# A change to a kernel

A Trainium2 kernel in raw Bass. Each change is traced through the code before it is run; then its result is given, and at the end why.

## The inputs

From the reference program:

~~~python
kernel_name = 'mk_prb_d1_jaxref_r4_11364c'
_drawn_inputs = setup_inputs
def setup_inputs(seed: int=0):
    np.random.seed(seed)
    _w = jnp.asarray
    def _L0_attn_setup():
        import jax, jax.numpy as jnp
        import numpy as np
        DIM = 256
        HEADS = 16
        HEAD_DIM = DIM // HEADS
        B, S = (4, 1024)
        key = jax.random.key(seed)
        ks = jax.random.split(key, 8)
        sc = 1.0 / np.sqrt(DIM)
        return {'x': jax.random.normal(ks[0], (B, S, DIM), dtype=jnp.float32), 'Wq': jax.random.normal(ks[1], (DIM, DIM), dtype=jnp.float32) * sc, 'Wk': jax.random.normal(ks[2], (DIM, DIM), dtype=jnp.float32) * sc, 'Wv': jax.random.normal(ks[3], (DIM, DIM), dtype=jnp.float32) * sc, 'Wp': jax.random.normal(ks[4], (DIM, DIM), dtype=jnp.float32) * sc, 'bp': jnp.zeros((DIM,), dtype=jnp.float32), 'conv_w': jax.random.normal(ks[5], (DIM, 3), dtype=jnp.float32) * (1.0 / np.sqrt(3.0)), 'conv_b': jnp.zeros((DIM,), dtype=jnp.float32)}
    _L0_attn_in = _L0_attn_setup()
    def _L0_ffn_setup():
        import jax, jax.numpy as jnp
        import numpy as np
        DIM = 256
        HIDDEN = 768
        SCALE = 1.0 / 127.0
        def _dequant(w_int, dtype):
            return w_int.astype(dtype) * jnp.asarray(SCALE, dtype)
        key = jax.random.key(seed)
        k_x, k_g, k_u, k_d = jax.random.split(key, 4)
        x = jax.random.normal(k_x, (4, 512, DIM), dtype=jnp.float32)
        w_gate = jax.random.randint(k_g, (HIDDEN, DIM), -127, 128, dtype=jnp.int32)
        w_up = jax.random.randint(k_u, (HIDDEN, DIM), -127, 128, dtype=jnp.int32)
        w_down = jax.random.randint(k_d, (DIM, HIDDEN), -127, 128, dtype=jnp.int32)
        return {'x': x, 'w_gate': w_gate, 'w_up': w_up, 'w_down': w_down}
    _L0_ffn_in = _L0_ffn_setup()
    _d = {'L0_attn_x': _L0_attn_in['x'], 'L0_attn_Wq': _L0_attn_in['Wq'], 'L0_attn_Wk': _L0_attn_in['Wk'], 'L0_attn_Wv': _L0_attn_in['Wv'], 'L0_attn_Wp': _L0_attn_in['Wp'], 'L0_attn_bp': _L0_attn_in['bp'], 'L0_attn_conv_w': _L0_attn_in['conv_w'], 'L0_attn_conv_b': _L0_attn_in['conv_b'], 'L0_ffn_w_gate': _L0_ffn_in['w_gate'], 'L0_ffn_w_up': _L0_ffn_in['w_up'], 'L0_ffn_w_down': _L0_ffn_in['w_down']}
    _x0 = _d['L0_attn_x']
    _d['L0_attn_x'] = jax.random.normal(jax.random.fold_in(jax.random.key(seed), 1), (8, 1024, 256), dtype=_x0.dtype)
    del _x0
    return _d
def setup_inputs(seed=0):
    import zlib
    import numpy as np
    out = dict(_drawn_inputs(seed))
    spreads = {'L0_attn_bp': (0.0, 2.0), 'L0_attn_conv_b': (0.0, 2.0)}
    factors = {'L0_attn_Wq': 64.0,
     'L0_attn_Wk': 64.0,
     'L0_attn_Wv': 64.0,
     'L0_attn_Wp': 8.0,
     'L0_attn_conv_w': 8.0}
    for name, (base, spread) in spreads.items():
        noise = np.random.default_rng([zlib.crc32(name.encode()), seed]).standard_normal(out[name].shape)
        drawn = base * np.exp(spread * noise) if base else spread * noise
        out[name] = jnp.asarray(drawn.astype(out[name].dtype))
    for name, factor in factors.items():
        out[name] = (out[name] * factor).astype(out[name].dtype)
    return out
~~~

## The kernel

This version passes the check below. Parts that the changes do not touch are left out, as marked.

~~~python
from contextlib import ExitStack
import concourse.bass as bass
from concourse import mybir
ALU = mybir.AluOpType
ACT = mybir.ActivationFunctionType
AX = mybir.AxisListType
F32 = mybir.dt.float32
F16 = mybir.dt.float16
I32 = mybir.dt.int32
P = 128
CHUNK = 512
TILES = CHUNK // P
PAIR = 2 * P
BANK = 512
HEADS = 16
EPS = 1e-5
FFN_SCALE = 1.0 / 127.0
EXPONENT = 0x7F800000
EXACT_INT = 2048.0
X_UP = 2.0 ** 10
W_UP = 2.0 ** 14
H_DOWN = 2.0 ** -20
TINY = 2.0 ** -96
WARM_UP = 14
D_BY_ACT = 4
X_SPLIT = 4
FIRST_X_SPLIT = 3
Y_SPLIT = (2, 3)
Y_PROJECT = 4
def build(nc, x, wqT, wkT, wvT, wpT, bp, conv_w, conv_b, wgT, wuT, wdT, out):
    NB, S, D = x.shape
    HID = wgT.shape[1]
    KT = D // P
    J = HID // P
    HPB = HEADS // KT
    HD = D // HEADS
    CB = S // CHUNK
    GROUP = 32
    G = P // GROUP
    DEN_TOKENS = CHUNK // 2
    VW = GROUP + 1
# ... lines 42 to 44 left out
    def at(b, c, per_step, k):
        return b * (CB * per_step) + (c * per_step + k)
    def side_of(b):
        return 1 if isinstance(b, int) and b == NB - 1 else 0
    with ExitStack() as ctx:
        def sb(name, shape, dt=F32):
            return ctx.enter_context(nc.sbuf_tensor(name, shape, dt))
        def sem(name):
            return ctx.enter_context(nc.semaphore(name))
        names = ["q", "k", "v", "p"]
        w_raw = {n: sb(f"w{n}_raw", [P, KT, D]) for n in names}
# ... lines 56 to 63 left out
        cb_raw = sb("cb_raw", [P, KT])
        cw = sb("cw", [P, KT, 3])
        cb = sb("cb", [P, KT])
        bp_sb = sb("bp_sb", [P, D])
        ident = sb("ident", [P, P])
        head_mask = sb("head_mask", [P, P])
        half = sb("half", [P, TILES])
        GROUPS = [["k", "v", "q"], ["g", "u"], ["d", "cw", "cb", "p"]]
        COL = {n: i for i, n in enumerate(sum(GROUPS, []))}
        maxima = sb("maxima", [P, len(COL)])
        over_all = sb("over_all", [P, len(COL)])
        group_max = sb("group_max", [len(COL), len(GROUPS)])
        spread = sb("spread", [len(COL), len(GROUPS), len(COL)])
# ... lines 77 to 82 left out
        def col(of, name):
            return of[:, COL[name]:COL[name] + 1]
        def group(of, g):
            return of[:, COL[GROUPS[g][0]]:COL[GROUPS[g][-1]] + 1]
# ... lines 87 to 107 left out
        q_neg = sb("q_neg", [P, KT, CHUNK])
        q_exp = sb("q_exp", [P, KT, CHUNK])
        q_relu = sb("q_relu", [P, KT, CHUNK])
        q_sb = sb("q_sb", [P, CB, KT, CHUNK])
        first_acc = sb("first_acc", [P, KT, VW])
        whole_acc = sb("whole_acc", [P, KT, VW])
        state = sb("state", [P, 2, KT, P])
        key_sums = sb("key_sums", [P, 2, KT, GROUP])
        den = sb("den", [P, DEN_TOKENS])
        rden = sb("rden", [P, CB, DEN_TOKENS])
        over_den = sb("over_den", [P, CB, KT, CHUNK])
        first_q_relu = over_den[:, 1, :, :]
        local = sb("local", [P, KT, S])
# ... lines 121 to 128 left out
        out_sb = sb("out_sb", [P, CB, TILES, D])
        ps = ctx.enter_context(nc.psum_tensor("ps", [P, 8, BANK], F32))
        def gate_bank(j):
            return 2 * ((j + 1) % 2)
        STATE = 6
        DEN = 7
        NUM = [4, 5]
        MAX_BANK = [7, STATE, 7]
        SPREAD_COL = 2 * P
        FIRST_TURNED = [6, 5]
        FIRST_Q = 4
        WP = [4, 5]
        DOWN = [gate_bank(J - 2), 7]
        LAST_DEN = [STATE, 7]
        LAST_NUM = [[6, 7], [2, 3]]
        LAST_WP = [[0, 1], [6, 7]]
        LAST_DOWN = [4, 5]
        def halves(bank):
            return ps[:, bank, :].rearrange("p (k n) -> p k n", k=2)
        w_in = {n: sem(f"w{n}_loaded") for n in ["q", "k", "v", "p", "g", "u", "d"]}
        small_in = sem("small_loaded")
        consts = sem("consts_made")
# ... lines 151 to 174 left out
        xb_summed = [sem(f"xb{c}_summed") for c in range(CB)]
        xn_h_ready, xn_l_ready = sem("xn_h_ready"), sem("xn_l_ready")
        turns_due = sem("turns_due")
        xh_turned, xl_turned, xT_ready = sem("xh_turned"), sem("xl_turned"), sem("xT_ready")
        kv_done, k_parts, v_ready, k_ready = sem("kv_done"), sem("k_parts"), sem("v_ready"), sem("k_ready")
        acc_done, state_ready = sem("acc_done"), sem("state_ready")
        acc_kept = sem("acc_kept")
        q_done, q_parts, q_ready = sem("q_done"), sem("q_parts"), sem("q_ready")
        k_flipped, q_flipped, q_read = sem("k_flipped"), sem("q_flipped"), sem("q_read")
        den_done, den_kept, den_inv = sem("den_done"), sem("den_kept"), sem("den_inv")
        den_spread = [sem(f"den{c}_spread") for c in range(CB)]
        q_divided, num_done = sem("q_divided"), sem("num_done")
        y_ready, yh_ready, yl_ready = sem("y_ready"), sem("yh_ready"), sem("yl_ready")
        wp_done, out_ready = sem("wp_done"), sem("out_ready")
        gu_done, silu_ready, hid_ready = sem("gu_done"), sem("silu_ready"), sem("hid_ready")
        hh_ready, hl_ready, down_done, res_ready = sem("hh_ready"), sem("hl_ready"), sem("down_done"), sem("res_ready")
        tap_scaled = sem("tap_scaled")
        mid_tap, left_tap, conv_done = sem("mid_tap"), sem("left_tap"), sem("conv_done")
# ... lines 193 to 204 left out
        def _(sp):
            def load_weights(n, w, raw):
                sp.dma_start(raw, w.rearrange("(k p) n -> p k n", p=P)).then_inc(w_in[n], 16)
            def ffn_rows(n, w):
                return ffn_raw[n][:, :].rearrange("p (k n) -> p k n", n=w.shape[1])
            def turn(b, c, pairs, slot):
                for tokens, channels, ready, turned in pairs:
                    sp.wait_ge(ready, at(b, c, 2, 0))
                    sp.sem_inc(turns_due, 1)
                    sp.dma_start_transpose(slot(channels).rearrange("p i k t -> p (i k) t"),
                                           tokens[:, :, :].rearrange("p i d -> p (i d)")).then_inc(turned, 16)
            def turn_x(b, c):
                turn(b, c, [(xn_h, xh, xn_h_ready, xh_turned), (xn_l, xl, xn_l_ready, xl_turned)],
                     lambda channels: channels[:, c, :, :, :])
            sp.dma_start(x_in[:, 0, 0:2, :], x_v[0][:, 0:2, :]).then_inc(first_x[0], 16)
            load_weights("q", wqT, w_raw["q"][:, :, :])
            load_weights("g", wgT, ffn_rows("g", wgT))
            load_weights("u", wuT, ffn_rows("u", wuT))
            sp.dma_start(x_in[:, 1, :, :], x_v[1]).then_inc(x_loaded[1], 16)
            load_weights("d", wdT, ffn_rows("d", wdT))
            load_weights("p", wpT, w_raw["p"][:, :, :])
            sp.dma_start(cw_raw[:, :, :], conv_w.rearrange("(k p) t -> p k t", p=P)).then_inc(small_in, 16)
            sp.dma_start(cb_raw[:, :], conv_b.rearrange("(k p) -> p k", p=P),
                         allow_slow_non_contiguous=True).then_inc(small_in, 16)
            sp.dma_start(bp_sb[:, :], bp.rearrange("(o n) -> o n", o=1).broadcast_to([P, D])).then_inc(bias_in, 16)
            def fill_bias(c):
                sp.dma_start(xb[:, c, :, :],
                             bp_sb[:, :].unsqueeze(1).broadcast_to([P, TILES, D])).then_inc(xb_filled[c], 16)
            sp.wait_ge(bias_in, 16)
            for c in range(CB):
                fill_bias(c)
            def spread_den(b, c):
                sp.wait_ge(den_inv, at(b, c, 1, 1))
                for k in range(KT):
                    for h in range(2):
                        rows = slice((2 * k + h) * GROUP, (2 * k + h) * GROUP + HPB)
                        sp.dma_start(over_den[:, c, k, h * DEN_TOKENS:(h + 1) * DEN_TOKENS],
                                     rden[rows, c, :].unsqueeze(1).broadcast_to([HPB, HD, DEN_TOKENS])
                                     ).then_inc(den_spread[c], 16)
            def store(b, c):
                sp.wait_ge(out_ready, at(b, c, 2, 2))
                sp.dma_start(out_v[b * CB + c], out_sb[:, c, :, :]).then_inc(out_stored[c], 16)
            def store_pair(b, c, p):
                tiles = slice(2 * p, 2 * p + 2)
                sp.wait_ge(out_ready, at(b, c, 2, p + 1))
                sp.dma_start(out_v[b * CB + c][:, tiles, :], out_sb[:, c, tiles, :]).then_inc(out_stored[c], 16)
            def step(b, c, attend, ahead):
                if attend:
                    spread_den(b - 1, c)
                if not ahead:
                    spread_den(b, 0)
                    spread_den(b, 1)
                if not (isinstance(b, int) and b == NB - 1):
                    sp.wait_ge(xn_ready, at(b, c, 2, 2))
                    if isinstance(b, int) and b == 0 and c == 0:
                        sp.wait_ge(first_normed, 1)
                    sp.dma_start(x_in[:, c, :, :], x_v[CB * b + (c + CB)]).then_inc(x_loaded[c], 16)
                if ahead:
                    turn_x(*((b, 1) if c == 0 else (b + 1, 0)))
                if attend:
                    store(b - 1, c)
                if not (isinstance(b, int) and b == NB - 1):
                    sp.wait_ge(res_ready, at(b, c, 2, 2))
                    fill_bias(c)
# ... lines 269 to 277 left out
            def add_x(b, c):
                pool.wait_ge(xb_filled[c], b * 16 + 16)
                pool.sem_inc(sums_due, 1)
                pool.dma_start(xb[:, c, :, :], x_v[CB * b + c], accum_op=ALU.add).then_inc(xb_summed[c], 16)
            def normalise(c, i):
                return nc.gpsimd.tensor_scalar(xn[:, i, :], x_in[:, c, i, :], neg_mean[:, c, i:i + 1],
                                               rstd[:, c, i:i + 1], ALU.add, ALU.mult)
# ... lines 285 to 356 left out
            def first_keys(p):
                pool.wait_ge(k_parts, p + 1)
                nc.gpsimd.tensor_tensor(k_sb[:, 2 * p:2 * p + 2, :], k_exp[:, p, :, :], k_relu[:, p, :, :],
                                        ALU.add).then_inc(k_ready, 1)
            def first_middle_taps():
                pool.wait_ge(taps_made, 2)
                pool.sem_inc(norms_due, 1)
                pool.wait_ge(xT_ready, 1)
                for k in range(KT):
                    nc.gpsimd.tensor_scalar(local[:, k, 0:CHUNK], xT[:, 0, k, 1:1 + CHUNK], cw[:, k, 1:2],
                                            cb[:, k:k + 1], ALU.mult, ALU.add).then_inc(mid_tap, 1)
# ... lines 368 to 371 left out
            def step(b, c, attend, ahead):
                if ahead:
                    nb, ncx = (b, 1) if c == 0 else (b + 1, 0)
                    layernorm(nb, ncx)
                    if isinstance(b, int) and b == 0 and c == 0:
                        first_keys(1)
                        for p in range(2):
                            if p == 1:
                                pool.wait_ge(max_spread[2], 1)
                                pool.sem_inc(norms_due, 1)
                            pool.wait_ge(xn_h_ready, p + 1)
                            tiles = slice(2 * p, 2 * p + 2)
                            nc.gpsimd.tensor_tensor(xn_l[:, tiles, :], xn[:, tiles, :], xn_h[:, tiles, :],
                                                    ALU.subtract).then_inc(xn_l_ready, 1)
                        pool.wait_ge(scaled[2], 1)
                        pool.sem_inc(norms_due, 1)
                        nc.gpsimd.tensor_scalar(d_w[0][:, D_BY_ACT:J, :],
                                                ffn_raw["d"][:, D_BY_ACT * D:J * D].rearrange("p (k n) -> p k n", n=D),
                                                col(scale_up, "d"), None, ALU.mult).then_inc(d_hi, 1)
                        add_x(0, 0)
                    add_x(nb, ncx)
                    if isinstance(b, int) and b == 0 and c == 0:
                        pool.wait_ge(kv_lo, 2)
                    put_xT(nb, ncx)
                if isinstance(b, int) and b == 0 and c == 0:
                    first_middle_taps()
# ... lines 398 to 410 left out
        def _(act):
            def x_high(b, c, pairs=(0, 1)):
                for p in pairs:
                    act.wait_ge(xn_ready, at(b, c, 2, p + 1))
                    if p == 0 and not (isinstance(b, int) and b == 0):
                        act.wait_ge(xh_turned, at(b, c, 16, -16))
                    tiles = slice(2 * p, 2 * p + 2)
                    nc.scalar.activation(xn_h[:, tiles, :], xn[:, tiles, :], ACT.Copy).then_inc(xn_h_ready, 1)
# ... lines 419 to 422 left out
            def high(dst, src, name, done):
                g = [name in names for names in GROUPS].index(True)
                act.wait_ge(scaled[g], 1)
                nc.scalar.activation(dst, src, ACT.Copy, scale=col(scale_up, name)).then_inc(done, 1)
            for p in range(2):
                act.wait_ge(first_turned, p + 1)
                nc.scalar.activation(xT[:, 0, :, 1 + p * PAIR:1 + (p + 1) * PAIR], halves(FIRST_TURNED[p]),
                                     ACT.Copy).then_inc(first_xT, 1)
            act.wait_ge(first_xT, 2)
            nc.scalar.activation(xh[:, 0, :, :, :], xT[:, 0, :, 1:1 + CHUNK].rearrange("p k (i t) -> p i k t", i=TILES),
                                 ACT.Copy).then_inc(first_xh, 1)
            def middle_tap(b, c, k):
                if k == 0:
                    if isinstance(b, int) and b == 0:
                        act.wait_ge(taps_made, 2)
                    else:
                        act.wait_ge(y_ready, at(b - 1, c, 2, 2))
                nc.scalar.activation(local[:, k, c * CHUNK:(c + 1) * CHUNK], xT[:, c, k, 1:1 + CHUNK],
                                     ACT.Identity, scale=cw[:, k, 1:2], bias=cb[:, k:k + 1]).then_inc(mid_tap, 1)
            def outer_tap(side, k):
                if side == 0 and k == 0:
                    act.wait_ge(k_ready, NB * CB * 2)
                nc.scalar.activation(tap_part[side][:, k, :], xT[:, 1, k, 2 * side:2 * side + CHUNK], ACT.Copy,
                                     scale=cw[:, k, 2 * side:2 * side + 1]).then_inc(tap_scaled, 1)
            def y_high(b, c, p):
                cols = slice(p * PAIR, (p + 1) * PAIR)
                act.wait_ge(y_ready, at(b, c, 2, p + 1))
                nc.scalar.activation(yh[:, :, cols], y[:, :, cols], ACT.Copy).then_inc(yh_ready, 1)
            def step(b, c, attend, ahead):
                past = not (isinstance(b, int) and b == 0 and c == 0)
                def key_parts(p):
                    bank = 2 * p
                    act.wait_ge(kv_done, at(b, c, 2, p + 1))
                    if past:
                        act.wait_ge(k_ready, at(b, c - 1, 2, p + 1))
                    nc.scalar.activation(k_neg[:, p, :, :], ps[:, bank:bank + 2, 0:D], ACT.Relu,
                                         scale=k_flip if past else -1.0 / X_UP).then_inc(k_flipped, 1)
# ... lines 460 to 463 left out
                    if past:
                        act.wait_ge(acc_done, at(b, c - 1, 2, p + 1))
                    elif p == 0:
                        act.wait_ge(ones_made, 3)
                    for i in range(2):
                        ins = nc.scalar.activation(v_sb[:, 2 * p + i, :, 0:GROUP],
# ... lines 470 to 485 left out
                def silu(j):
                    act.wait_ge(gu_done, at(b, c, J, j + 1))
                    if past or j >= 2:
                        act.wait_ge(hid_ready, at(b, c, J, j - 1))
                    nc.scalar.activation(act_g[:, j % 2, :], ps[:, gate_bank(j), :], ACT.Silu,
                                         scale=silu_in).then_inc(silu_ready, 1)
                def hidden_high(j):
                    act.wait_ge(hid_ready, at(b, c, J, j + 1))
                    if past and j == 0:
                        act.wait_ge(down_done, at(b, c - 1, 2, 2))
                    nc.scalar.activation(hh[:, j, :], hid[:, j % 2, :], ACT.Copy).then_inc(hh_ready, 1)
# ... lines 497 to 557 left out
        def _(dve):
# ... lines 559 to 589 left out
            def x_low(b, c, p):
                dve.wait_ge(xn_h_ready, at(b, c, 2, p - 1))
                if p == 0:
                    dve.wait_ge(xl_turned, at(b, c, 16, -16))
                tiles = slice(2 * p, 2 * p + 2)
                nc.vector.tensor_tensor(xn_l[:, tiles, :], xn[:, tiles, :], xn_h[:, tiles, :],
                                        ALU.subtract).then_inc(xn_l_ready, 1)
            ops = [0]
            def scale_op(ins):
                ops[0] += 1
                ins.then_inc(small_op, 1)
                dve.wait_ge(small_op, ops[0])
            def across(g):
                n = len(GROUPS[g])
                dve.wait_ge(max_turned[g], 1)
                nc.vector.tensor_reduce(group_max[0:n, g:g + 1], ps[0:n, MAX_BANK[g], 0:P], AX.X, ALU.max).then_inc(max_found[g], 1)
                dve.wait_ge(max_found[g], 1)
                nc.vector.tensor_scalar(spread[0:n, g, 0:n], ident[0:n, 0:n], group_max[0:n, g:g + 1], None,
                                        ALU.mult).then_inc(max_spread[g], 1)
            def powers(g):
# ... lines 610 to 616 left out
                scale_op(nc.vector.tensor_scalar(up, up, W_UP, None, ALU.mult))
            def maximum(n, src, dims):
                g = [n in names for names in GROUPS].index(True)
                nc.vector.tensor_reduce(col(maxima, n), src, dims, ALU.max,
                                        apply_absolute_value=True).then_inc(maxed[g], 1)
            def weight_maximum(n):
                dve.wait_ge(w_in[n], 16)
                if n in w_raw:
                    maximum(n, w_raw[n][:, :, :], AX.XY)
                else:
                    maximum(n, ffn_raw[n][:, :], AX.X)
            def low(dst, src, name, hi, halved, n, done):
                dve.wait_ge(halved, n)
                nc.vector.scalar_tensor_tensor(out=dst, in0=src, scalar=col(scale_up, name), in1=hi, op0=ALU.mult,
                                               op1=ALU.subtract).then_inc(done, 1)
            def ffn_blocks(n, k):
                return ffn_raw[n][:, :].rearrange("p (k n) -> p k n", k=k)
            def gate_up_high(n, w, src):
                nc.vector.tensor_scalar(w, src, col(scale_up, n), None, ALU.mult).then_inc(gate_up_hi, 1)
            def feature_scales(n, flip, down):
                nc.vector.tensor_scalar(flip, col(power, n), -1.0 / (X_UP * W_UP), None, ALU.mult)
                return nc.vector.tensor_scalar(down, col(power, n), 1.0 / (X_UP * W_UP), None, ALU.mult)
# ... lines 639 to 654 left out
            def gate_up_scales():
                powers(1)
                nc.vector.tensor_scalar(silu_in, col(power, "g"), FFN_SCALE / (X_UP * W_UP), None, ALU.mult)
                nc.vector.tensor_scalar(h_mul, col(scale_up, "g"), H_DOWN / W_UP, None, ALU.mult).then_inc(scaled[1], 1)
                scale_op(nc.vector.tensor_scalar(wide[:, 0:2], group(over_all, 1), EXACT_INT, None, ALU.is_gt))
                nc.vector.tensor_reduce(gate_up_wide[:, :], wide[:, 0:2], AX.X, ALU.max).then_inc(gate_up_seen, 1)
            def gate_up_low_halves():
                dve.wait_ge(gate_up_seen, 1)
                with dve.If(dve.value_load(gate_up_wide[0:1, 0:1].bitcast(I32))):
                    for n, w in (("g", g_w), ("u", u_w)):
                        low(w[1][:, :, :], ffn_blocks(n, KT), n, w[0][:, :, :], gate_up_hi, 3, gate_up_lo)
            def late_maxima():
                weight_maximum("p")
                dve.wait_ge(small_in, 32)
                maximum("cw", cw_raw[:, :, :], AX.XY)
                maximum("cb", cb_raw[:, :], AX.X)
            def down_scales():
                powers(2)
                scale_op(nc.vector.scalar_tensor_tensor(out=part_d, in0=col(power, "g"),
                                                        scalar=FFN_SCALE ** 2 / (H_DOWN * X_UP * W_UP * W_UP),
                                                        in1=col(power, "u"), op0=ALU.mult, op1=ALU.mult))
                nc.vector.tensor_scalar(wide[:, 2:3], col(over_all, "d"), EXACT_INT, None,
                                        ALU.is_gt).then_inc(down_seen, 1)
                nc.vector.tensor_tensor(f_down, part_d, col(power, "d"), ALU.mult).then_inc(scaled[2], 1)
            def down_low_half():
                dve.wait_ge(down_seen, 1)
                with dve.If(dve.value_load(wide[0:1, 2:3].bitcast(I32))):
                    low(d_w[1][:, :, :], ffn_blocks("d", J), "d", d_w[0][:, :, :], d_hi, 2, d_lo)
            def projection_scales():
                nc.vector.scalar_tensor_tensor(out=y_down, in0=col(power, "p"), scalar=2 * W_UP ** -2, in1=part_b,
                                               op0=ALU.mult, op1=ALU.mult)
            def attention_scales():
# ... lines 687 to 693 left out
                scale_op(nc.vector.tensor_scalar(y_up, part_c, W_UP / 2, None, ALU.mult))
                nc.vector.tensor_tensor(cb[:, :], cb_raw[:, :], y_up.broadcast_to([P, KT]), ALU.mult).then_inc(taps_made, 1)
                nc.vector.scalar_tensor_tensor(out=cw[:, :, :], in0=cw_raw[:, :, :], scalar=1.0 / X_UP,
                                               in1=y_up.unsqueeze(2).broadcast_to([P, KT, 3]), op0=ALU.mult,
# ... lines 698 to 700 left out
            def divide_one(b, c, bank):
                dve.wait_ge(den_done, at(b, c, 1, 1))
                if not (isinstance(b, int) and b == 0 and c == 0):
                    dve.wait_ge(den_inv, at(b, c, 1, 0))
                nc.vector.tensor_scalar(den[:, :], ps[:, bank, 0:DEN_TOKENS], 1e-6, None, ALU.max).then_inc(den_kept, 1)
                if not (isinstance(b, int) and b == 0):
                    dve.wait_ge(den_spread[c], b * 64)
                dve.wait_ge(den_kept, at(b, c, 1, 1))
                nc.vector.reciprocal(rden[:, c, :], den[:, :]).then_inc(den_inv, 1)
            def divide_q(b, c):
                dve.wait_ge(den_spread[c], b * 64 + 64)
                nc.vector.tensor_tensor(q_sb[:, c, :, :], q_sb[:, c, :, :], over_den[:, c, :, :],
                                        ALU.mult).then_inc(q_divided, 1)
            def put_y(b, c, p, banks):
                cols = slice(p * PAIR, (p + 1) * PAIR)
                dve.wait_ge(num_done, at(b, c, 1, 1))
                if p == 0:
                    dve.wait_ge(conv_done, at(b, c, KT, KT))
                if not (isinstance(b, int) and b == 0 and c == 0):
                    dve.wait_ge(yl_ready, at(b, c, 2, p - 1))
                    dve.wait_ge(wp_done, at(b, c, 2, p - 1))
                both = ps[:, banks[0]:banks[1] + 1, cols]
                nc.vector.scalar_tensor_tensor(out=y[:, :, cols], in0=both, scalar=attn_to_y,
                                               in1=local[:, :, c * CHUNK + p * PAIR:c * CHUNK + (p + 1) * PAIR],
                                               op0=ALU.mult, op1=ALU.add).then_inc(y_ready, 1)
            def y_low(b, c, p):
                cols = slice(p * PAIR, (p + 1) * PAIR)
                dve.wait_ge(yh_ready, at(b, c, 2, p + 1))
                nc.vector.tensor_tensor(yl[:, :, cols], y[:, :, cols], yh[:, :, cols],
                                        ALU.subtract).then_inc(yl_ready, 1)
            def output(b, c, p, banks):
                dve.wait_ge(wp_done, at(b, c, 2, p + 1))
                dve.wait_ge(res_ready, at(b, c, 2, p + 1))
                if not (isinstance(b, int) and b == 0):
                    dve.wait_ge(out_stored[c], b * 16)
                nc.vector.scalar_tensor_tensor(out=out_sb[:, c, 2 * p:2 * p + 2, :], in0=halves(banks[p]),
                                               scalar=y_down, in1=res[:, c, 2 * p:2 * p + 2, :],
                                               op0=ALU.mult, op1=ALU.add).then_inc(out_ready, 1)
            def last_output(banks):
                dve.wait_ge(wp_done, NB * CB * 2)
                dve.wait_ge(res_ready, NB * CB * 2)
                dve.wait_ge(out_stored[1], (NB - 1) * 16)
                for i in range(2):
                    nc.vector.scalar_tensor_tensor(out=out_sb[:, 1, 2 + i, :], in0=ps[:, banks[1], i * D:(i + 1) * D],
                                                   scalar=y_down, in1=res[:, 1, 2 + i, :],
                                                   op0=ALU.mult, op1=ALU.add).then_inc(out_ready, 1)
            def tap(b, c, k, side):
                done, before = (left_tap, mid_tap) if side == 0 else (conv_done, left_tap)
                dve.wait_ge(before, at(b, c, KT, k + 1))
                here = local[:, k, c * CHUNK:(c + 1) * CHUNK]
                nc.vector.scalar_tensor_tensor(out=here, in0=xT[:, c, k, side:side + CHUNK],
                                               scalar=cw[:, k, side:side + 1], in1=here,
                                               op0=ALU.mult, op1=ALU.add).then_inc(done, 1)
            def step(b, c, attend, ahead):
# ... lines 755 to 758 left out
                def put_k(p):
                    dve.wait_ge(k_parts, at(b, c, 2, p + 1))
                    if past:
                        dve.wait_ge(acc_done, at(b, c - 1, 2, p + 1))
                    nc.vector.tensor_tensor(k_sb[:, 2 * p:2 * p + 2, :], k_exp[:, p, :, :], k_relu[:, p, :, :],
                                            ALU.add).then_inc(k_ready, 1)
                def relu_q():
                    dve.wait_ge(q_flipped, at(b, c, 1, 1))
                    if past and not (isinstance(b, int) and b == 0):
                        dve.wait_ge(q_ready, at(b, c - 1, 1, 1))
                    bank = 0 if past else FIRST_Q
                    nc.vector.tensor_scalar(q_relu[:, :, :], ps[:, bank:bank + 2, :], q_down, 0.0, ALU.mult,
                                            ALU.max).then_inc(q_read, 1)
                def put_first_q():
                    dve.wait_ge(q_parts, 1)
                    dve.wait_ge(q_read, 1)
                    nc.vector.tensor_tensor(q_sb[:, 0, :, :], q_sb[:, 0, :, :], first_q_relu,
                                            ALU.add).then_inc(q_ready, 1)
                def put_q(b, c):
                    dve.wait_ge(q_parts, at(b, c, 1, 1))
                    dve.wait_ge(q_read, at(b, c, 1, 1))
                    nc.vector.tensor_tensor(q_sb[:, c, :, :], q_exp[:, :, :], q_relu[:, :, :],
                                            ALU.add).then_inc(q_ready, 1)
                def put_state():
                    dve.wait_ge(acc_done, at(b, c, 2, 2))
                    acc = ps[:, STATE, 0:KT * VW].rearrange("p (k n) -> p k n", k=KT)
                    if c == 0:
                        nc.vector.tensor_copy(first_acc[:, :, :], acc).then_inc(acc_kept, 1)
                        return
                    if isinstance(b, int) and b == 0:
                        dve.wait_ge(consts, 7)
                        dve.wait_ge(ones_made, 4)
                    dve.wait_ge(acc_kept, at(b, c, 1, 0))
                    nc.vector.tensor_tensor(whole_acc[:, :, :], first_acc[:, :, :], acc, ALU.add).then_inc(acc_kept, 1)
                    dve.wait_ge(acc_kept, at(b, c, 1, 1))
                    nc.vector.tensor_tensor(
                        state[:, side_of(b), :, :].rearrange("p k (g n) -> p k g n", n=GROUP),
                        whole_acc[:, :, 0:GROUP].unsqueeze(2).broadcast_to([P, KT, G, GROUP]),
                        head_mask[:, :].rearrange("p (g n) -> p g n", n=GROUP).unsqueeze(1)
                        .broadcast_to([P, KT, G, GROUP]), ALU.mult)
                    nc.vector.tensor_tensor(key_sums[:, side_of(b), :, 0:HPB],
                                            whole_acc[:, :, GROUP:VW].broadcast_to([P, KT, HPB]),
                                            head_mask[:, 0:P:HD].unsqueeze(1).broadcast_to([P, KT, HPB]),
                                            ALU.mult).then_inc(state_ready, 1)
                def hidden(j):
                    dve.wait_ge(silu_ready, at(b, c, J, j + 1))
                    if past or j >= 2:
                        dve.wait_ge(hl_ready, at(b, c, J, j - 1))
                    nc.vector.scalar_tensor_tensor(out=hid[:, j % 2, :], in0=act_g[:, j % 2, :], scalar=h_mul,
                                                   in1=ps[:, gate_bank(j) + 1, :], op0=ALU.mult,
                                                   op1=ALU.mult).then_inc(hid_ready, 1)
                def hidden_low(j):
                    dve.wait_ge(hh_ready, at(b, c, J, j + 1))
                    nc.vector.tensor_tensor(hl[:, j, :], hid[:, j % 2, :], hh[:, j, :],
                                            ALU.subtract).then_inc(hl_ready, 1)
                def put_res(p, banks):
                    dve.wait_ge(down_done, at(b, c, 2, p + 1))
                    dve.wait_ge(xb_summed[c], b * 16 + 16)
# ... lines 817 to 942 left out
        def _(pe):
            def tiles_of(bank):
                return ps[:, bank, :].rearrange("p (i t) -> p i t", i=TILES)
            TERMS = [(0, 0), (1, 0), (0, 1)]
            def three(dst, stat, mov):
                for n, (s, m) in enumerate(TERMS):
                    for k in range(KT):
                        ins = nc.tensor.matmul(dst, stat(s, k), mov(m, k), start=(n == 0 and k == 0),
                                               stop=(n == len(TERMS) - 1 and k == KT - 1))
                return ins
            pe.wait_ge(consts, 7)
            def warm(n):
                for _ in range(n):
                    nc.tensor.matmul(ps[:, 3, 0:P], ident[:, :], ident[:, :], start=True, stop=True)
            def turn_maxima(g):
                pe.wait_ge(maxed[g], len(GROUPS[g]))
                if g == 2:
                    pe.wait_ge(scaled[0], 1)
                nc.tensor.transpose(ps[0:len(GROUPS[g]), MAX_BANK[g], 0:P], group(maxima, g),
                                    ident[:, :]).then_inc(max_turned[g], 1)
            def spread_maxima(g):
                n = len(GROUPS[g])
                pe.wait_ge(max_spread[g], 1)
                nc.tensor.matmul(ps[:, MAX_BANK[g], SPREAD_COL:SPREAD_COL + n], ones[0:n, :], spread[0:n, g, 0:n], start=True,
                                 stop=True).then_inc(reduced[g], 1)
# ... lines 968 to 977 left out
            def project_first(p, i, n):
                pe.wait_ge(first_xT, p + 1)
                pe.wait_ge(w_in[n], 16)
                t, half = 2 * p + i, "kv".index(n)
                for k in range(KT):
                    ins = nc.tensor.matmul(ps[:, t, half * D:(half + 1) * D], xT[:, 0, k, 1 + t * P:1 + (t + 1) * P],
                                           w_raw[n][:, k, :], start=(k == 0), stop=(k == KT - 1))
                if (i, n) == (1, "v"):
                    ins.then_inc(kv_done, 1)
# ... lines 987 to 994 left out
                        ins = nc.tensor.matmul(ps[g:g + GROUP, bank, 0:DEN_TOKENS], key_sums[:, side_of(b), k, :],
                                               q_sb[:, c, k, h * DEN_TOKENS:(h + 1) * DEN_TOKENS], start=True, stop=True,
                                               tile_position=(0, g))
                ins.then_inc(den_done, 1)
            def numerators(b, c, banks):
                pe.wait_ge(q_divided, at(b, c, 1, 1))
                for k in range(KT):
                    ins = nc.tensor.matmul(ps[:, banks[k], :], state[:, side_of(b), k, :], q_sb[:, c, k, :], start=True, stop=True)
                ins.then_inc(num_done, 1)
            def project_y(b, c, p, banks):
                pe.wait_ge(yl_ready, at(b, c, 2, p + 1))
                for i in range(2):
                    t = slice((2 * p + i) * P, (2 * p + i + 1) * P)
                    ins = three(ps[:, banks[p], i * D:(i + 1) * D], lambda s, k: (yh, yl)[s][:, k, t],
                                lambda m, k: p_w[m][:, k, :])
                ins.then_inc(wp_done, 1)
            def step(b, c, attend, ahead):
                zero = isinstance(b, int) and b == 0
# ... lines 1013 to 1034 left out
                def accumulate(p):
                    pe.wait_ge(k_ready, at(b, c, 2, p + 1))
                    pe.wait_ge(v_ready, at(b, c, 2, p + 1))
                    if p == 0 and past:
                        pe.wait_ge(acc_kept, at(b, c, 1, 0))
                    for i in (2 * p, 2 * p + 1):
                        for k in range(KT):
                            for g in range(G):
                                rows = slice(g * GROUP, (g + 1) * GROUP)
                                ins = nc.tensor.matmul(ps[rows, STATE, k * VW:(k + 1) * VW],
                                                       k_sb[:, i, k * P + g * GROUP:k * P + (g + 1) * GROUP],
                                                       v_sb[:, i, k * G + g, :], start=(i == 0 and k == 0),
                                                       stop=(i == TILES - 1), skip_group_check=True,
                                                       tile_position=(0, g * GROUP))
                    ins.then_inc(acc_done, 1)
                def project_q():
                    if past:
                        pe.wait_ge(v_ready, at(b, c, 2, 1))
                    else:
                        pe.wait_ge(first_xl, 1)
                        pe.wait_ge(q_hi, 1)
                        pe.wait_ge(q_lo, 1)
                    bank = 0 if past else FIRST_Q
                    for m in range(KT):
                        ins = three(tiles_of(bank + m), lambda s, k: q_w[s][:, k, m * P:(m + 1) * P],
                                    lambda s, k: x2[s][:, c, :, k, :])
                    ins.then_inc(q_done, 1)
                def gate_up(j):
                    if j == 0:
                        pe.wait_ge(v_ready, at(b, c, 2, 2))
                    elif j == 1 and not past:
                        pe.wait_ge(v_ready, 1)
                    elif j == 1:
                        pe.wait_ge(q_read, at(b, c, 1, 1))
                    else:
                        pe.wait_ge(hid_ready, at(b, c, J, j - 1))
                    for n, w in enumerate((g_w, u_w)):
                        dst = tiles_of(gate_bank(j) + n)
                        cols = slice(j * P, (j + 1) * P)
                        for k in range(KT):
                            nc.tensor.matmul(dst, w[0][:, k, cols], xh[:, c, :, k, :], start=(k == 0), stop=False)
                    with pe.If(is_wide["gate_up"]):
                        pe.wait_ge(gate_up_lo, 2)
                        for n, w in enumerate((g_w, u_w)):
                            for k in range(KT):
                                nc.tensor.matmul(tiles_of(gate_bank(j) + n), w[1][:, k, j * P:(j + 1) * P],
                                                 xh[:, c, :, k, :], start=False, stop=False)
                    for n, w in enumerate((g_w, u_w)):
                        for k in range(KT):
                            ins = nc.tensor.matmul(tiles_of(gate_bank(j) + n), w[0][:, k, j * P:(j + 1) * P],
                                                   xl[:, c, :, k, :], start=False, stop=(k == KT - 1))
                    ins.then_inc(gu_done, 1)
                def down(p, banks):
                    def both(h, w, j, start=False, stop=False):
                        for i in range(2):
                            t = slice((2 * p + i) * P, (2 * p + i + 1) * P)
                            ins = nc.tensor.matmul(ps[:, banks[p], i * D:(i + 1) * D], h[:, j, t], w[:, j, :],
                                                   start=start and i == 0, stop=stop, skip_group_check=True)
                        return ins
                    def high_half(j):
                        if p == 0:
                            pe.wait_ge(hh_ready, at(b, c, J, j + 1))
                        both(hh, d_w[0], j, start=(j == 0))
                    def low_half(j):
                        if p == 0:
                            pe.wait_ge(hl_ready, at(b, c, J, j + 1))
                        return both(hl, d_w[0], j, stop=(j == J - 1))
                    for j in range(J - 1):
                        high_half(j)
                    for j in range(J - 2):
                        low_half(j)
                    high_half(J - 1)
                    with pe.If(is_wide["down"]):
                        pe.wait_ge(d_lo, 1)
                        for j in range(J):
                            both(hh, d_w[1], j)
                    for j in range(J - 2, J):
                        ins = low_half(j)
                    ins.then_inc(down_done, 1)
# ... lines 1114 to 1175 left out
                else:
                    gate_up(2)
                    denominators(b, 0, LAST_DEN[0])
                    gate_up(3)
                    denominators(b, 1, LAST_DEN[1])
                    gate_up(4)
                    project_y(b - 1, c, 0, WP)
                    gate_up(5)
                    project_y(b - 1, c, 1, WP)
                    numerators(b, 0, LAST_NUM[0])
                    pe.wait_ge(hid_ready, at(b, c, J, J))
                    pe.wait_ge(out_ready, at(b - 1, c, 2, 1))
                    down(0, LAST_DOWN)
                    numerators(b, 1, LAST_NUM[1])
                    project_y(b, 0, 0, LAST_WP[0])
                    project_y(b, 0, 1, LAST_WP[0])
                    pe.wait_ge(out_ready, at(b - 1, c, 2, 2))
                    down(1, LAST_DOWN)
                    project_y(b, 1, 0, LAST_WP[1])
                    project_y(b, 1, 1, LAST_WP[1])
            is_wide = {}
            run(pe, step)
_T = ["L0_attn_Wq", "L0_attn_Wk", "L0_attn_Wv", "L0_attn_Wp", "L0_ffn_w_gate", "L0_ffn_w_up", "L0_ffn_w_down"]
_INS = ["L0_attn_x", "L0_attn_Wq", "L0_attn_Wk", "L0_attn_Wv", "L0_attn_Wp", "L0_attn_bp", "L0_attn_conv_w",
        "L0_attn_conv_b", "L0_ffn_w_gate", "L0_ffn_w_up", "L0_ffn_w_down"]
def kernel(**inputs):
# ... lines 1202 to 1207 left out
    for name in _INS:
# ... lines 1209 to 1211 left out
        args.append(nc.dram_tensor(f"in_{name}_dram", a.shape, _mybir.dt.from_np(a.dtype), kind="ExternalInput").ap())
    x = arrays["in_L0_attn_x_dram"]
    out = nc.dram_tensor("out_0_dram", x.shape, _mybir.dt.from_np(x.dtype), kind="ExternalOutput").ap()
# ... lines 1215 to 1218 left out
~~~

## The check

Each version is built for the chip and then run in the instruction-level simulator with its race detector on. The run must end, and the outputs must be finite and agree with the reference within bounds. A version can fail by a data race, a semaphore race, a deadlock, NaN or inf, wrong values, a read of memory that it has not written, or a refusal by the build. The simulator fills memory that was never written with NaN and refuses most reads of bytes that still belong to an earlier tile.

## Change 1, to the kernel above

~~~diff
--- before.py
+++ after.py
@@ -67,6 +67,7 @@
         bp_sb = sb("bp_sb", [P, D])
         ident = sb("ident", [P, P])
         head_mask = sb("head_mask", [P, P])
+        group_mask = sb("group_mask", [P, GROUP])
         half = sb("half", [P, TILES])
         GROUPS = [["k", "v", "q"], ["g", "u"], ["d", "cw", "cb", "p"]]
         COL = {n: i for i, n in enumerate(sum(GROUPS, []))}
@@ -111,7 +112,7 @@
         q_sb = sb("q_sb", [P, CB, KT, CHUNK])
         first_acc = sb("first_acc", [P, KT, VW])
         whole_acc = sb("whole_acc", [P, KT, VW])
-        state = sb("state", [P, 2, KT, P])
+        state = sb("state", [P, 2, KT, GROUP])
         key_sums = sb("key_sums", [P, 2, KT, GROUP])
         den = sb("den", [P, DEN_TOKENS])
         rden = sb("rden", [P, CB, DEN_TOKENS])
@@ -132,7 +133,8 @@
             return 2 * ((j + 1) % 2)
         STATE = 6
         DEN = 7
-        NUM = [4, 5]
+        NUM = [4, 5, 6, 7]
+        NUM_COL = 2 * P
         MAX_BANK = [7, STATE, 7]
         SPREAD_COL = 2 * P
         FIRST_TURNED = [6, 5]
@@ -140,8 +142,8 @@
         WP = [4, 5]
         DOWN = [gate_bank(J - 2), 7]
         LAST_DEN = [STATE, 7]
-        LAST_NUM = [[6, 7], [2, 3]]
-        LAST_WP = [[0, 1], [6, 7]]
+        LAST_NUM = [[6, 7, 2, 3], [0, 1, 6, 7]]
+        LAST_WP = [[2, 3], [0, 6]]
         LAST_DOWN = [4, 5]
         def halves(bank):
             return ps[:, bank, :].rearrange("p (k n) -> p k n", k=2)
@@ -178,7 +180,7 @@
         xh_turned, xl_turned, xT_ready = sem("xh_turned"), sem("xl_turned"), sem("xT_ready")
         kv_done, k_parts, v_ready, k_ready = sem("kv_done"), sem("k_parts"), sem("v_ready"), sem("k_ready")
         acc_done, state_ready = sem("acc_done"), sem("state_ready")
-        acc_kept = sem("acc_kept")
+        acc_kept, mask_made = sem("acc_kept"), sem("mask_made")
         q_done, q_parts, q_ready = sem("q_done"), sem("q_parts"), sem("q_ready")
         k_flipped, q_flipped, q_read = sem("k_flipped"), sem("q_flipped"), sem("q_read")
         den_done, den_kept, den_inv = sem("den_done"), sem("den_kept"), sem("den_inv")
@@ -217,7 +219,11 @@
                 turn(b, c, [(xn_h, xh, xn_h_ready, xh_turned), (xn_l, xl, xn_l_ready, xl_turned)],
                      lambda channels: channels[:, c, :, :, :])
             sp.dma_start(x_in[:, 0, 0:2, :], x_v[0][:, 0:2, :]).then_inc(first_x[0], 16)
-            load_weights("q", wqT, w_raw["q"][:, :, :])
+            def load_query_weights():
+                src = wqT.rearrange("(k p) n -> p k n", p=P)
+                for to, start, n in ((0, 0, P), (P, 2 * P - GROUP, GROUP), (P + GROUP, P, P - GROUP)):
+                    sp.dma_start(w_raw["q"][:, :, to:to + n], src[:, :, start:start + n]).then_inc(w_in["q"], 16)
+            load_query_weights()
             load_weights("g", wgT, ffn_rows("g", wgT))
             load_weights("u", wuT, ffn_rows("u", wuT))
             sp.dma_start(x_in[:, 1, :, :], x_v[1]).then_inc(x_loaded[1], 16)
@@ -446,7 +452,7 @@
                                      scale=cw[:, k, 2 * side:2 * side + 1]).then_inc(tap_scaled, 1)
             def y_high(b, c, p):
                 cols = slice(p * PAIR, (p + 1) * PAIR)
-                act.wait_ge(y_ready, at(b, c, 2, p + 1))
+                act.wait_ge(y_ready, at(b, c, 2, 2))
                 nc.scalar.activation(yh[:, :, cols], y[:, :, cols], ACT.Copy).then_inc(yh_ready, 1)
             def step(b, c, attend, ahead):
                 past = not (isinstance(b, int) and b == 0 and c == 0)
@@ -620,7 +626,7 @@
                 nc.vector.tensor_reduce(col(maxima, n), src, dims, ALU.max,
                                         apply_absolute_value=True).then_inc(maxed[g], 1)
             def weight_maximum(n):
-                dve.wait_ge(w_in[n], 16)
+                dve.wait_ge(w_in[n], 48 if n == "q" else 16)
                 if n in w_raw:
                     maximum(n, w_raw[n][:, :, :], AX.XY)
                 else:
@@ -711,18 +717,23 @@
                 dve.wait_ge(den_spread[c], b * 64 + 64)
                 nc.vector.tensor_tensor(q_sb[:, c, :, :], q_sb[:, c, :, :], over_den[:, c, :, :],
                                         ALU.mult).then_inc(q_divided, 1)
-            def put_y(b, c, p, banks):
-                cols = slice(p * PAIR, (p + 1) * PAIR)
+            def put_y(b, c, k, banks):
                 dve.wait_ge(num_done, at(b, c, 1, 1))
-                if p == 0:
-                    dve.wait_ge(conv_done, at(b, c, KT, KT))
-                if not (isinstance(b, int) and b == 0 and c == 0):
-                    dve.wait_ge(yl_ready, at(b, c, 2, p - 1))
-                    dve.wait_ge(wp_done, at(b, c, 2, p - 1))
-                both = ps[:, banks[0]:banks[1] + 1, cols]
-                nc.vector.scalar_tensor_tensor(out=y[:, :, cols], in0=both, scalar=attn_to_y,
-                                               in1=local[:, :, c * CHUNK + p * PAIR:c * CHUNK + (p + 1) * PAIR],
-                                               op0=ALU.mult, op1=ALU.add).then_inc(y_ready, 1)
+                dve.wait_ge(conv_done, at(b, c, KT, k + 1))
+                if k == 0 and not (isinstance(b, int) and b == 0 and c == 0):
+                    dve.wait_ge(yl_ready, at(b, c, 2, 0))
+                    dve.wait_ge(wp_done, at(b, c, 2, 0))
+                cols = slice(NUM_COL + k * P, NUM_COL + (k + 1) * P)
+                if banks[2] == banks[0] + 2:
+                    parts = [(ps[:, banks[0]:banks[0] + TILES, cols], slice(0, CHUNK))]
+                else:
+                    parts = [(ps[:, banks[2 * p]:banks[2 * p] + 2, cols], slice(p * PAIR, (p + 1) * PAIR)) for p in range(2)]
+                for part, to in parts:
+                    near = local[:, k, c * CHUNK + to.start:c * CHUNK + to.stop]
+                    ins = nc.vector.scalar_tensor_tensor(out=y[:, k, to].rearrange("p (i t) -> p i t", t=P), in0=part,
+                                                         scalar=attn_to_y, in1=near.rearrange("p (i t) -> p i t", t=P),
+                                                         op0=ALU.mult, op1=ALU.add)
+                ins.then_inc(y_ready, 1)
             def y_low(b, c, p):
                 cols = slice(p * PAIR, (p + 1) * PAIR)
                 dve.wait_ge(yh_ready, at(b, c, 2, p + 1))
@@ -788,14 +799,14 @@
                     if isinstance(b, int) and b == 0:
                         dve.wait_ge(consts, 7)
                         dve.wait_ge(ones_made, 4)
+                        nc.vector.tensor_reduce(group_mask[:, :], head_mask[:, :].rearrange("p (g n) -> p n g", n=GROUP),
+                                                AX.X, ALU.max).then_inc(mask_made, 1)
+                        dve.wait_ge(mask_made, 1)
                     dve.wait_ge(acc_kept, at(b, c, 1, 0))
                     nc.vector.tensor_tensor(whole_acc[:, :, :], first_acc[:, :, :], acc, ALU.add).then_inc(acc_kept, 1)
                     dve.wait_ge(acc_kept, at(b, c, 1, 1))
-                    nc.vector.tensor_tensor(
-                        state[:, side_of(b), :, :].rearrange("p k (g n) -> p k g n", n=GROUP),
-                        whole_acc[:, :, 0:GROUP].unsqueeze(2).broadcast_to([P, KT, G, GROUP]),
-                        head_mask[:, :].rearrange("p (g n) -> p g n", n=GROUP).unsqueeze(1)
-                        .broadcast_to([P, KT, G, GROUP]), ALU.mult)
+                    nc.vector.tensor_tensor(state[:, side_of(b), :, :], whole_acc[:, :, 0:GROUP],
+                                            group_mask[:, :].unsqueeze(1).broadcast_to([P, KT, GROUP]), ALU.mult)
                     nc.vector.tensor_tensor(key_sums[:, side_of(b), :, 0:HPB],
                                             whole_acc[:, :, GROUP:VW].broadcast_to([P, KT, HPB]),
                                             head_mask[:, 0:P:HD].unsqueeze(1).broadcast_to([P, KT, HPB]),
@@ -998,8 +1009,15 @@
                 ins.then_inc(den_done, 1)
             def numerators(b, c, banks):
                 pe.wait_ge(q_divided, at(b, c, 1, 1))
-                for k in range(KT):
-                    ins = nc.tensor.matmul(ps[:, banks[k], :], state[:, side_of(b), k, :], q_sb[:, c, k, :], start=True, stop=True)
+                for turn in range(G):
+                    for r in range(G):
+                        t = (r + turn) % G
+                        for k in range(KT):
+                            rows, g = slice(r * GROUP, (r + 1) * GROUP), (r - k) % G * GROUP
+                            ins = nc.tensor.matmul(ps[g:g + GROUP, banks[t], NUM_COL + k * P:NUM_COL + (k + 1) * P],
+                                                   state[rows, side_of(b), k, :], q_sb[rows, c, k, t * P:(t + 1) * P],
+                                                   start=True, stop=True, skip_group_check=True,
+                                                   tile_position=(r * GROUP, g))
                 ins.then_inc(num_done, 1)
             def project_y(b, c, p, banks):
                 pe.wait_ge(yl_ready, at(b, c, 2, p + 1))
@@ -1040,12 +1058,13 @@
                     for i in (2 * p, 2 * p + 1):
                         for k in range(KT):
                             for g in range(G):
-                                rows = slice(g * GROUP, (g + 1) * GROUP)
+                                at_row = (g + k) % G * GROUP
+                                rows = slice(at_row, at_row + GROUP)
                                 ins = nc.tensor.matmul(ps[rows, STATE, k * VW:(k + 1) * VW],
                                                        k_sb[:, i, k * P + g * GROUP:k * P + (g + 1) * GROUP],
                                                        v_sb[:, i, k * G + g, :], start=(i == 0 and k == 0),
                                                        stop=(i == TILES - 1), skip_group_check=True,
-                                                       tile_position=(0, g * GROUP))
+                                                       tile_position=(0, at_row))
                     ins.then_inc(acc_done, 1)
                 def project_q():
                     if past:
@@ -1182,10 +1201,11 @@
                     project_y(b - 1, c, 0, WP)
                     gate_up(5)
                     project_y(b - 1, c, 1, WP)
-                    numerators(b, 0, LAST_NUM[0])
                     pe.wait_ge(hid_ready, at(b, c, J, J))
                     pe.wait_ge(out_ready, at(b - 1, c, 2, 1))
+                    numerators(b, 0, LAST_NUM[0])
                     down(0, LAST_DOWN)
+                    pe.wait_ge(y_ready, at(b, 0, 2, 2))
                     numerators(b, 1, LAST_NUM[1])
                     project_y(b, 0, 0, LAST_WP[0])
                     project_y(b, 0, 1, LAST_WP[0])
~~~

### Trace

**Step 1. Hunks in order.** Constants: D=256, KT=2, G=4, GROUP=32, HD=16, HPB=8, VW=33, CB=2, NB=8, J=6, TILES=4.
- New SBUF `group_mask` [128,32].
- `state` shrinks to [128,2,2,32].
- `NUM` = banks 4,5,6,7; `NUM_COL` = 256.
- `LAST_NUM` = [[6,7,2,3],[0,1,6,7]]; `LAST_WP` = [[2,3],[0,6]].
- New semaphore `mask_made`.
- Wq loaded by three DMAs, columns permuted, `w_in["q"]` reaches 48.
- `y_high` waits for `y_ready` at(b,c,2,2).
- `weight_maximum("q")` waits for 48.
- `put_y` works per k and reads columns 256+128k of four banks.
- `put_state` builds `group_mask` and the narrow `state`.
- `numerators` becomes 32 row- and column-tiled matmuls.
- `accumulate` writes quadrant (g+k)%4.
- Last step: `numerators(b,0)` moved below two waits; new `y_ready` wait.

The call sites in the DVE and PE `step`, `denominators` and `run` are partly left out.

**Step 2. Wq permutation against `accumulate`.** Destination columns 128:160 take source 224:256; 160:256 take 128:224. For k=1, q partition group r holds channel group (r−1)%4. `accumulate` puts group g at row (g+1)%4, so row r holds group (r−1)%4. They agree. In `numerators`, `g = (r - k) % G * GROUP` returns the output to natural order. Three DMAs give 3×16 = 48, and only the full 48 is awaited. Consistent.

**Step 3. Flags in `accumulate`.** At i=0,k=0 four `start=True` matmuls clear quadrants 0..3 of bank 6; k=1 writes columns 33:66, bits clear, and overwrites. The rotation leaves this intact. The row tile stays 0 throughout.

**Step 4. Masks.** `group_mask[p,n]` = max over g of `head_mask[p,g*32+n]`. With a block mask of 16 this is 1 where n//16 equals (p%32)//16, unchanged under rotation by 32. It is written after `consts` 7, and `dve.wait_ge(mask_made, 1)` precedes the read. The reduce follows the `c == 0` return, so it runs once, at b=0, c=1. `key_sums` column j marks partition block j; `spread_den` broadcasts row j to partitions 16j..16j+15 of `over_den`, the same permuted layout as `q_sb`. The division is self-consistent.

**Step 5. Row tiles in `numerators`.** Does a bank × quadrant get two row tiles at once? Turn 0: r=0 bank t0 (quadrants 0, 3), r=1 t1 (1, 0), r=2 t2 (2, 1), r=3 t3 (3, 2). Turn 1: r=0 t1 (0, 3), r=1 t2 (1, 0). Bank t1 quadrant 0 is written by row tile 1 (turn 0, k=1, instruction 3) and by row tile 0 (turn 1, k=0, instruction 8), with no semaphore between. The Trainium skill, "PSUM — Partial Sum Buffer", states that two TensorE writes from different row tiles of one tiling mode into one bank × quadrant raise a collision, even on disjoint columns, and that software must synchronise them. Between instructions 3 and 8, row tile 0 is used only by instructions 0 and 1, and the tiles are 32×32 at positions (32,0) and (0,0), so nothing in the array forces 8 to follow the end of 3. This is a possible bank conflict on the first call. Each bank × quadrant × column range is written once, so the `start=True` clears lose no sums.

**Step 6. Mid-kernel banks.** `NUM` now also covers bank 6 (STATE) and bank 7 (DEN, DOWN[1]). `numerators` waits only on `q_divided` at(b,c,1,1).
- Bank 7: `q_divided` follows `den_spread`, `den_inv` and the `den_kept` read of bank 7, so the denominator read is finished before the write.
- Bank 6, earlier reader: `put_state` reads columns 0:66 on DVE. It is ordered if it stands before `divide_q` in DVE order.
- Bank 6, later writer: `put_y` reads `ps[:, 4:8, cols]` on DVE. The next `accumulate` into bank 6 waits on `k_ready`, `v_ready`, `acc_kept` only. `put_k` of the next step increments `k_ready` on DVE, which orders it transitively only if it completes after `put_y`.
- Bank 7, later writer: `down(1, DOWN)` writes columns 0:512 of bank 7, over columns 256:512 that `put_y` reads. `down` with p=1 has no wait of its own outside the `is_wide["down"]` branch; the diff adds none in the attending step. Whether an existing wait follows `put_y` lies in left-out lines. No printed line closes it.

**Step 7. `y_ready` counts.** Two increments per chunk remain (k=0,1). `y_high` waits for both, since `y[:, :, cols]` spans both k. `middle_tap` waits at(b−1,c,2,2), still both. For k=0 `put_y` waits `yl_ready` and `wp_done` at(b,c,2,0), all of the previous chunk. That needs `project_y` p=1 of the previous chunk before `put_y` k=0. In the last step `project_y(b,0,1)` waits for `yl_ready` at(b,0,2,2); a deadlock would need that count to depend on `put_y(b,1,0)`, which rests on left-out lines. In split parts only the last instruction increments; both write disjoint `y` ranges on DVE.

**Step 8. Last step, b=7, c=1, `numerators(7,0,[6,7,2,3])`.** Banks 2,3: gate_bank(4)=2, covered by `hid_ready` at(7,1,6,6). Bank 6: den of chunk 0, covered by `q_divided` at(7,0,1,1)=15. Bank 7: written by `denominators(b, 1, LAST_DEN[1])` and read by `divide_one(7,1,7)` at columns 0:256. Before the change bank 7 was already in LAST_NUM[0]; the call moved later, behind `hid_ready` and `out_ready`, which only adds order.

**Step 9. `numerators(7,1,[0,1,6,7])`.** `pe.wait_ge(y_ready, at(b, 0, 2, 2))` = 30 closes the reads of banks 6,7. Banks 0,1 are gate_bank(5), closed by `hid_ready`. It still waits `q_divided` 16.

**Step 10. `project_y(7,0,·,[2,3])`.** Banks 2,3 were read by `put_y(7,0)`; `yl_ready` follows `y_high`, which waits for `y_ready` 30. Meanwhile `put_y(7,1)` reads 0,1,6,7, disjoint. Closed.

**Step 11. `project_y(7,1,·,[0,6])`.** `yl_ready` 31 and 32 follow `y_ready` 32, so `put_y(7,1)` has finished with banks 0 and 6. `output` reads bank 0 while PE writes bank 6; `last_output` waits `wp_done` 32. No overlap remains.

**Step 12. Legality and space.** `tile_position=(r*32, g)` matches the start partitions of `state[rows]`, `q_sb[rows]` and the output; N=128 fp32 fits the bank. `put_y` has one PSUM input, shape [128,4,128], and `near` matches. SBUF shrinks by 1536−128 bytes per partition.

**Step 13. Weighing.** Values, layouts and the last step's waits agree with one another. Two places stay open. The row-tiled matmuls share bank × quadrant across turns without a semaphore, five instructions apart. The extension of `NUM` to banks 6 and 7 adds cross-engine conflicts with `accumulate`, `put_state` and `down(1)` while no wait was added in the attending step. Neither is certain from the printed lines, yet both lead to the same failure, first at the first `numerators` call (batch 0 attended during b=1). The forecast is a PSUM data race.

Verdict before the run: it fails with a data race (chance of passing: 35 in 100).

### Result

The version failed with a data race.

~~~text
PsumBankConflict: PSUM bank conflict (core 0): PE WRITE(ps) and the earlier PE WRITE(ps) both use PSUM bank 5, partitions 0-31, and nothing orders them: the earlier instruction is PE instruction #440 and engine PE is only synchronized with PE instructions through #388. PSUM collision: two Tensor Engine matmuls from different row tiles (stationary operands at SBUF partitions 32 and 0, tiling mode 32x32) write the same PSUM bank quadrant (partitions 0-31 and 0-31) without ordering. The PE array runs different row tiles of one tiling mode concurrently; on trn2 this is NRT error 1004 (PSUM_COLLISION) at 4 or more fp32 columns per matmul and silently wrong sums at 1-2 columns.
Prior Instruction I-2970 :  PE Matmult out=[dt.float32@ps_set+2944:[[4096, 32], [1, 128]]] in=[dt.float32@q_sb_set+66176:[[2048, 32], [1, 128]], dt.float32@state_set+4128:[[128, 32], [1, 32]]] start_tensor_calc=True stop_tensor_calc=True tile_size=(32, 32) tile_position=(32, 0) 
Current Instruction I-2975 :  PE Matmult out=[dt.float32@ps_set+2816:[[4096, 32], [1, 128]]] in=[dt.float32@q_sb_set+128:[[2048, 32], [1, 128]], dt.float32@state_set:[[128, 32], [1, 32]]] start_tensor_calc=True stop_tensor_calc=True tile_size=(32, 32) tile_position=(0, 0) 
~~~

## Trying a fix

Step 5 found it: I-2970 (row 32, turn 0, k=1) and I-2975 (row 0, turn 1, k=0) write bank 5, partitions 0-31. PE is synchronized only through #388, before #440. Each turn must complete before the next; within a turn, row tiles use different banks.

~~~diff
--- before.py
+++ after.py
@@ -182,4 +182,5 @@
         acc_done, state_ready = sem("acc_done"), sem("state_ready")
         acc_kept, mask_made = sem("acc_kept"), sem("mask_made")
+        num_turned = sem("num_turned")
         q_done, q_parts, q_ready = sem("q_done"), sem("q_parts"), sem("q_ready")
         k_flipped, q_flipped, q_read = sem("k_flipped"), sem("q_flipped"), sem("q_read")
@@ -1011,4 +1012,6 @@
                 pe.wait_ge(q_divided, at(b, c, 1, 1))
                 for turn in range(G):
+                    if turn > 0:
+                        pe.wait_ge(num_turned, at(b, c, G - 1, turn))
                     for r in range(G):
                         t = (r + turn) % G
@@ -1019,4 +1022,6 @@
                                                    start=True, stop=True, skip_group_check=True,
                                                    tile_position=(r * GROUP, g))
+                    if turn < G - 1:
+                        ins.then_inc(num_turned, 1)
                 ins.then_inc(num_done, 1)
             def project_y(b, c, p, banks):
~~~

Matmuls complete in program order, so the increment on a turn's last matmul covers all eight before the next turn starts. Three increments per call match at(b, c, 3, turn), and the final matmul still raises num_done once. The count needs one call per chunk, in order. The open risk is step 6: put_y, put_state and down now share banks 6 and 7, and their order rests on left-out lines that this patch does not touch. Chance of passing: 66 in 100.

The patched version failed with a data race.

~~~text
PsumBankConflict: PSUM bank conflict (core 0): DVE READ(ps) and the earlier PE WRITE(ps) both use PSUM bank 6, partitions 32-63, and nothing orders them: the earlier instruction is PE instruction #3354 and engine DVE is only synchronized with PE instructions through #3340. Two engines may not access one 2048-byte PSUM bank within the same 32-partition quadrant at the same time, reads included and whether or not their bytes overlap (here partitions 32-63 on PE and 0-127 on DVE): the bank is one single-ported RAM per partition and the hardware does not arbitrate. On trn2 the NEFF runs to completion and NRT reports TRAINIUM_NC_ERROR_TYPE_PSUM_COLLISION (NRT_EXEC_COMPLETED_WITH_ERR, code 1004), a colliding read can return corrupted data and a colliding Activation or DVE write is mostly dropped; measured for every pairing of a PE write, an Activation read or write and a DVE read or write in one block, clean across quadrants and across banks. Order the two with a semaphore wait, or put them on different banks. (neuron-cc's scheduler fences such pairs, in a pass concourse does not run; Tile
~~~

### A second try, on top of the first

The run shows the first fault gone and another, which it hid, exposed; step 6 suspected these banks. DVE reads all of bank 6 while PE's #3354 writes partitions 32-63; DVE knows PE only through #3340. The text is cut at its end and names no instruction. Likely put_state, released by acc_done, reads STATE = 6 while numerators writes NUM[2] = 6, whose first turn reaches partitions 32-63 at r=2, k=1; numerators waits for q_divided, not acc_kept. The change set this off with NUM = [4, 5, 6, 7]. LAST_DEN and DOWN also use banks 6 and 7, so one added wait leaves further pairs. Eight 128-column blocks fit in two full banks. With one bank per k, quadrant g is written only by row tile (g/32+k)%4, so the turn semaphore becomes unnecessary as well.

~~~diff
--- before.py
+++ after.py
@@ -134,6 +134,5 @@
         STATE = 6
         DEN = 7
-        NUM = [4, 5, 6, 7]
-        NUM_COL = 2 * P
+        NUM = [4, 5]
         MAX_BANK = [7, STATE, 7]
         SPREAD_COL = 2 * P
@@ -143,6 +142,6 @@
         DOWN = [gate_bank(J - 2), 7]
         LAST_DEN = [STATE, 7]
-        LAST_NUM = [[6, 7, 2, 3], [0, 1, 6, 7]]
-        LAST_WP = [[2, 3], [0, 6]]
+        LAST_NUM = [[6, 7], [2, 3]]
+        LAST_WP = [[0, 1], [6, 7]]
         LAST_DOWN = [4, 5]
         def halves(bank):
@@ -182,5 +181,4 @@
         acc_done, state_ready = sem("acc_done"), sem("state_ready")
         acc_kept, mask_made = sem("acc_kept"), sem("mask_made")
-        num_turned = sem("num_turned")
         q_done, q_parts, q_ready = sem("q_done"), sem("q_parts"), sem("q_ready")
         k_flipped, q_flipped, q_read = sem("k_flipped"), sem("q_flipped"), sem("q_read")
@@ -725,15 +723,7 @@
                     dve.wait_ge(yl_ready, at(b, c, 2, 0))
                     dve.wait_ge(wp_done, at(b, c, 2, 0))
-                cols = slice(NUM_COL + k * P, NUM_COL + (k + 1) * P)
-                if banks[2] == banks[0] + 2:
-                    parts = [(ps[:, banks[0]:banks[0] + TILES, cols], slice(0, CHUNK))]
-                else:
-                    parts = [(ps[:, banks[2 * p]:banks[2 * p] + 2, cols], slice(p * PAIR, (p + 1) * PAIR)) for p in range(2)]
-                for part, to in parts:
-                    near = local[:, k, c * CHUNK + to.start:c * CHUNK + to.stop]
-                    ins = nc.vector.scalar_tensor_tensor(out=y[:, k, to].rearrange("p (i t) -> p i t", t=P), in0=part,
-                                                         scalar=attn_to_y, in1=near.rearrange("p (i t) -> p i t", t=P),
-                                                         op0=ALU.mult, op1=ALU.add)
-                ins.then_inc(y_ready, 1)
+                nc.vector.scalar_tensor_tensor(out=y[:, k, :], in0=ps[:, banks[k], :], scalar=attn_to_y,
+                                               in1=local[:, k, c * CHUNK:(c + 1) * CHUNK],
+                                               op0=ALU.mult, op1=ALU.add).then_inc(y_ready, 1)
             def y_low(b, c, p):
                 cols = slice(p * PAIR, (p + 1) * PAIR)
@@ -1012,16 +1002,12 @@
                 pe.wait_ge(q_divided, at(b, c, 1, 1))
                 for turn in range(G):
-                    if turn > 0:
-                        pe.wait_ge(num_turned, at(b, c, G - 1, turn))
                     for r in range(G):
                         t = (r + turn) % G
                         for k in range(KT):
                             rows, g = slice(r * GROUP, (r + 1) * GROUP), (r - k) % G * GROUP
-                            ins = nc.tensor.matmul(ps[g:g + GROUP, banks[t], NUM_COL + k * P:NUM_COL + (k + 1) * P],
+                            ins = nc.tensor.matmul(ps[g:g + GROUP, banks[k], t * P:(t + 1) * P],
                                                    state[rows, side_of(b), k, :], q_sb[rows, c, k, t * P:(t + 1) * P],
                                                    start=True, stop=True, skip_group_check=True,
                                                    tile_position=(r * GROUP, g))
-                    if turn < G - 1:
-                        ins.then_inc(num_turned, 1)
                 ins.then_inc(num_done, 1)
             def project_y(b, c, p, banks):
@@ -1207,9 +1193,8 @@
                     gate_up(5)
                     project_y(b - 1, c, 1, WP)
+                    numerators(b, 0, LAST_NUM[0])
                     pe.wait_ge(hid_ready, at(b, c, J, J))
                     pe.wait_ge(out_ready, at(b - 1, c, 2, 1))
-                    numerators(b, 0, LAST_NUM[0])
                     down(0, LAST_DOWN)
-                    pe.wait_ge(y_ready, at(b, 0, 2, 2))
                     numerators(b, 1, LAST_NUM[1])
                     project_y(b, 0, 0, LAST_WP[0])
~~~

Bank lists and last-step call order return to those of the passing kernel, while the narrow state, the permuted Wq and the 32x32 tiles stay. Each bank and quadrant has one row tile, and y_high's wait for both y_ready increments closes the reads of banks 4 and 5 before project_y. Two risks remain: different row tiles now share a bank in disjoint quadrants, which the measured rule allows, and put_y's stricter waits meet left-out DVE order in the last step. Chance of passing: 77 in 100.

The patched version passed the check.

The run confirms that the bank assignment passes without turn waits; it was not run on a chip. It cures the fault in `numerators`, but gives up the four-bank spread and the last step's moved call. "Each turn must complete before the next" describes one cure for the change's bank assignment, not a need: one bank per k also serves. "Which the measured rule allows" rests on the bank × quadrant rule; the vendor's tiling guide is stricter and bars different row tiles from one bank at the same time, so this check does not settle that risk. "DVE reads all of bank 6" overstates it: only partitions are given. Naming `put_state`, and expecting further pairs, guessed at left-out lines; no hunk was tested alone.

## Why change 1 failed

Two rules decide the case, both from the Trainium skill, "PSUM — Partial Sum Buffer". Different row tiles of one tiling mode may not write one bank × quadrant unsynchronised, even on disjoint columns. Nor may two engines access one bank × quadrant at the same time, reads included.

Before the change, each matmul in `numerators` spanned all 128 rows, so no two row tiles could meet, and `NUM = [4, 5]` kept the writes of the calls with `NUM` off the bank that `put_state` reads. The rotation kept banks apart only within a turn. The wider list made `numerators` write bank 6 and `put_y` read it, beside the accesses of `accumulate` and `put_state`, and the change added no wait for this in the attending step.

A chip would likely be harmed by the first fault: the skill measured error 1004 at four or more fp32 columns, and these write 128. The second pair, PE write against DVE read, is of a kind that it measured as a collision too. Not run on a chip.

The trace in hindsight. The forecast was right. Step 5 decided the reported failure, and Step 6 named bank 6 as the second danger, which the first try's run then showed. At least three details of the trace are false, and none changes the verdict. Step 10's "Meanwhile" is wrong: `put_y(7,1)` at k=0 waits for `wp_done` at(7,1,2,0) = 30, so it starts only after both `project_y(7,0,·)` calls have finished. Step 5 puts instructions 0 and 1 between 3 and 8, but they come before 3; row tile 0 is not used between 3 and 8 at all. Step 13 expects both faults first at the first `numerators` call; that does not fit the bank 6 pair, since the first try ran past PE instruction #440 and the pair was reported only at #3354. Step 5's "possible" and Step 13's "Neither is certain" are settled for the row tiles, and a DVE read against a PE write in bank 6 is settled too. Which DVE read and which PE write they were, and Step 6's doubts about bank 7, stay unsettled; the patched version restores `NUM = [4, 5]`. Steps 6, 7 and the timing "during b=1" in Step 13 rested on left-out `step` and `run` lines; Step 4 assumed the layout of `head_mask`.

To carry over. When matmuls are split into row tiles with `tile_position`, list for every instruction the bank × quadrant and the row tile, across the whole loop and not one turn. Any bank × quadrant written by two row tiles of one tiling mode needs a semaphore wait or an explicit drain between them, even on disjoint columns. When a bank list grows, check the other engines' accesses to each added bank as well.
